# Pacing the embedding-row gathers on the GpSimd queue in a raw Bass field-interaction and top-MLP kernel

A Trainium2 kernel in raw Bass, reviewed for correctness before it was run.

## The reference

~~~python
import numpy as np
import jax
import jax.numpy as jnp
def _softmax(x, axis=-1):
    return jax.nn.softmax(x, axis=axis)
def _gelu(x):
    return jax.nn.gelu(x, approximate=True)
def _silu(x):
    return jax.nn.silu(x)
def _sigmoid(x):
    return jax.nn.sigmoid(x)
def _layernorm(x, axis=-1, eps=1e-05):
    m = jnp.mean(x, axis=axis, keepdims=True)
    v = jnp.var(x, axis=axis, keepdims=True)
    return (x - m) / jnp.sqrt(v + eps)
def _scatter_add(tgt, idx, src, axis=0):
    return tgt.at[idx].add(src)
def _segment_sum(src, seg, n):
    return jax.ops.segment_sum(src, seg, n)
kernel_name = 'mk_dlrm_tower_d1_rec_r8_5889e6'
def setup_inputs(seed: int=0):
    np.random.seed(seed)
    _w = jnp.asarray
    def _rec_inputs():
        import jax
        import jax.numpy as jnp
        _tk = jax.random.key(seed)
        dense_ctx = jax.random.normal(jax.random.fold_in(_tk, 190), (512, 16), jnp.float32)
        ids = jnp.stack([jax.random.randint(jax.random.fold_in(_tk, 200 + f), (512,), 0, v, jnp.int32) for f, v in enumerate([1250, 1250, 12500, 1250, 12500, 1250, 12500, 1250, 1000, 12500, 125000, 1250, 1250, 12500, 12500, 125000, 1250, 1000, 1250, 125000, 1250, 1000, 1250, 12500, 1250, 1250, 1250, 1250, 1250, 1250, 1250, 1250])], axis=1)
        tbl_0 = 0.05 * jax.random.normal(jax.random.fold_in(_tk, 500 + 0), (1250, 64), jnp.float32)
        tbl_1 = 0.05 * jax.random.normal(jax.random.fold_in(_tk, 500 + 1), (1250, 64), jnp.float32)
        tbl_2 = 0.05 * jax.random.normal(jax.random.fold_in(_tk, 500 + 2), (12500, 64), jnp.float32)
        tbl_3 = 0.05 * jax.random.normal(jax.random.fold_in(_tk, 500 + 3), (1250, 64), jnp.float32)
        tbl_4 = 0.05 * jax.random.normal(jax.random.fold_in(_tk, 500 + 4), (12500, 64), jnp.float32)
        tbl_5 = 0.05 * jax.random.normal(jax.random.fold_in(_tk, 500 + 5), (1250, 64), jnp.float32)
        tbl_6 = 0.05 * jax.random.normal(jax.random.fold_in(_tk, 500 + 6), (12500, 64), jnp.float32)
        tbl_7 = 0.05 * jax.random.normal(jax.random.fold_in(_tk, 500 + 7), (1250, 64), jnp.float32)
        tbl_8 = 0.05 * jax.random.normal(jax.random.fold_in(_tk, 500 + 8), (1000, 64), jnp.float32)
        tbl_9 = 0.05 * jax.random.normal(jax.random.fold_in(_tk, 500 + 9), (12500, 64), jnp.float32)
        tbl_10 = 0.05 * jax.random.normal(jax.random.fold_in(_tk, 500 + 10), (125000, 64), jnp.float32)
        tbl_11 = 0.05 * jax.random.normal(jax.random.fold_in(_tk, 500 + 11), (1250, 64), jnp.float32)
        tbl_12 = 0.05 * jax.random.normal(jax.random.fold_in(_tk, 500 + 12), (1250, 64), jnp.float32)
        tbl_13 = 0.05 * jax.random.normal(jax.random.fold_in(_tk, 500 + 13), (12500, 64), jnp.float32)
        tbl_14 = 0.05 * jax.random.normal(jax.random.fold_in(_tk, 500 + 14), (12500, 64), jnp.float32)
        tbl_15 = 0.05 * jax.random.normal(jax.random.fold_in(_tk, 500 + 15), (125000, 64), jnp.float32)
        tbl_16 = 0.05 * jax.random.normal(jax.random.fold_in(_tk, 500 + 16), (1250, 64), jnp.float32)
        tbl_17 = 0.05 * jax.random.normal(jax.random.fold_in(_tk, 500 + 17), (1000, 64), jnp.float32)
        tbl_18 = 0.05 * jax.random.normal(jax.random.fold_in(_tk, 500 + 18), (1250, 64), jnp.float32)
        tbl_19 = 0.05 * jax.random.normal(jax.random.fold_in(_tk, 500 + 19), (125000, 64), jnp.float32)
        tbl_20 = 0.05 * jax.random.normal(jax.random.fold_in(_tk, 500 + 20), (1250, 64), jnp.float32)
        tbl_21 = 0.05 * jax.random.normal(jax.random.fold_in(_tk, 500 + 21), (1000, 64), jnp.float32)
        tbl_22 = 0.05 * jax.random.normal(jax.random.fold_in(_tk, 500 + 22), (1250, 64), jnp.float32)
        tbl_23 = 0.05 * jax.random.normal(jax.random.fold_in(_tk, 500 + 23), (12500, 64), jnp.float32)
        tbl_24 = 0.05 * jax.random.normal(jax.random.fold_in(_tk, 500 + 24), (1250, 64), jnp.float32)
        tbl_25 = 0.05 * jax.random.normal(jax.random.fold_in(_tk, 500 + 25), (1250, 64), jnp.float32)
        tbl_26 = 0.05 * jax.random.normal(jax.random.fold_in(_tk, 500 + 26), (1250, 64), jnp.float32)
        tbl_27 = 0.05 * jax.random.normal(jax.random.fold_in(_tk, 500 + 27), (1250, 64), jnp.float32)
        tbl_28 = 0.05 * jax.random.normal(jax.random.fold_in(_tk, 500 + 28), (1250, 64), jnp.float32)
        tbl_29 = 0.05 * jax.random.normal(jax.random.fold_in(_tk, 500 + 29), (1250, 64), jnp.float32)
        tbl_30 = 0.05 * jax.random.normal(jax.random.fold_in(_tk, 500 + 30), (1250, 64), jnp.float32)
        tbl_31 = 0.05 * jax.random.normal(jax.random.fold_in(_tk, 500 + 31), (1250, 64), jnp.float32)
        _rk = jax.random.fold_in(_tk, 7)
        W_top1 = 0.0606339 * jax.random.normal(jax.random.fold_in(_tk, 801), (272, 512), jnp.float32)
        W_top2 = 0.0441942 * jax.random.normal(jax.random.fold_in(_tk, 802), (512, 256), jnp.float32)
        W_top3 = 0.0625 * jax.random.normal(jax.random.fold_in(_tk, 803), (256, 1), jnp.float32)
        b_top1 = jnp.zeros((512,), jnp.float32)
        b_top2 = jnp.zeros((256,), jnp.float32)
        return (dense_ctx, ids, tbl_0, tbl_1, tbl_2, tbl_3, tbl_4, tbl_5, tbl_6, tbl_7, tbl_8, tbl_9, tbl_10, tbl_11, tbl_12, tbl_13, tbl_14, tbl_15, tbl_16, tbl_17, tbl_18, tbl_19, tbl_20, tbl_21, tbl_22, tbl_23, tbl_24, tbl_25, tbl_26, tbl_27, tbl_28, tbl_29, tbl_30, tbl_31, W_top1, b_top1, W_top2, b_top2, W_top3)
    dense_ctx, ids, tbl_0, tbl_1, tbl_2, tbl_3, tbl_4, tbl_5, tbl_6, tbl_7, tbl_8, tbl_9, tbl_10, tbl_11, tbl_12, tbl_13, tbl_14, tbl_15, tbl_16, tbl_17, tbl_18, tbl_19, tbl_20, tbl_21, tbl_22, tbl_23, tbl_24, tbl_25, tbl_26, tbl_27, tbl_28, tbl_29, tbl_30, tbl_31, W_top1, b_top1, W_top2, b_top2, W_top3 = _rec_inputs()
    def _L0_rec_setup():
        import jax, jax.numpy as jnp
        import numpy as np
        EMB_DIM = 64
        NUM_FIELDS = 32
        NUM_PAIRS = NUM_FIELDS * (NUM_FIELDS - 1) // 2
        D1 = 256
        BATCH = 256
        key = jax.random.key(seed)
        k1, k2, k3 = jax.random.split(key, 3)
        feat_emb = jax.random.normal(k1, (BATCH, NUM_FIELDS, EMB_DIM), dtype=jnp.float32)
        lim_k = float(np.sqrt(6.0 / (EMB_DIM + EMB_DIM)))
        kernel = jax.random.uniform(k2, (EMB_DIM, NUM_PAIRS, EMB_DIM), minval=-lim_k, maxval=lim_k, dtype=jnp.float32)
        lim_w = float(np.sqrt(6.0 / (NUM_PAIRS + D1)))
        W = jax.random.uniform(k3, (D1, NUM_PAIRS), minval=-lim_w, maxval=lim_w, dtype=jnp.float32)
        b = jnp.zeros((D1,), dtype=jnp.float32)
        return {'feat_emb': feat_emb, 'kernel': kernel, 'W': W, 'b': b}
    _L0_rec_all = _L0_rec_setup()
    _L0_rec_in = {k: v for k, v in _L0_rec_all.items() if k in ('kernel', 'W', 'b')}
    del _L0_rec_all
    return {'dense_ctx': dense_ctx, 'ids': ids, 'tbl_0': tbl_0, 'tbl_1': tbl_1, 'tbl_2': tbl_2, 'tbl_3': tbl_3, 'tbl_4': tbl_4, 'tbl_5': tbl_5, 'tbl_6': tbl_6, 'tbl_7': tbl_7, 'tbl_8': tbl_8, 'tbl_9': tbl_9, 'tbl_10': tbl_10, 'tbl_11': tbl_11, 'tbl_12': tbl_12, 'tbl_13': tbl_13, 'tbl_14': tbl_14, 'tbl_15': tbl_15, 'tbl_16': tbl_16, 'tbl_17': tbl_17, 'tbl_18': tbl_18, 'tbl_19': tbl_19, 'tbl_20': tbl_20, 'tbl_21': tbl_21, 'tbl_22': tbl_22, 'tbl_23': tbl_23, 'tbl_24': tbl_24, 'tbl_25': tbl_25, 'tbl_26': tbl_26, 'tbl_27': tbl_27, 'tbl_28': tbl_28, 'tbl_29': tbl_29, 'tbl_30': tbl_30, 'tbl_31': tbl_31, 'W_top1': W_top1, 'b_top1': b_top1, 'W_top2': W_top2, 'b_top2': b_top2, 'W_top3': W_top3, 'L0_rec_kernel': _L0_rec_in['kernel'], 'L0_rec_W': _L0_rec_in['W'], 'L0_rec_b': _L0_rec_in['b']}
def reference(dense_ctx, ids, tbl_0, tbl_1, tbl_2, tbl_3, tbl_4, tbl_5, tbl_6, tbl_7, tbl_8, tbl_9, tbl_10, tbl_11, tbl_12, tbl_13, tbl_14, tbl_15, tbl_16, tbl_17, tbl_18, tbl_19, tbl_20, tbl_21, tbl_22, tbl_23, tbl_24, tbl_25, tbl_26, tbl_27, tbl_28, tbl_29, tbl_30, tbl_31, W_top1, b_top1, W_top2, b_top2, W_top3, L0_rec_kernel, L0_rec_W, L0_rec_b):
    import jax
    import jax.numpy as jnp
    def _L0_rec_ref(feat_emb, kernel, W, b):
        import jax, jax.numpy as jnp
        import numpy as np
        EMB_DIM = 64
        NUM_FIELDS = 32
        NUM_PAIRS = NUM_FIELDS * (NUM_FIELDS - 1) // 2
        D1 = 256
        BATCH = 256
        num_fields = feat_emb.shape[1]
        rows, cols = np.triu_indices(num_fields, k=1)
        p = feat_emb[:, rows, :]
        q = feat_emb[:, cols, :]
        pij = jnp.einsum('bpe,dpe,bpd->bp', p, kernel, q)
        return pij @ W.T + b
    e = jnp.stack([tbl_0[ids[:, 0]], tbl_1[ids[:, 1]], tbl_2[ids[:, 2]], tbl_3[ids[:, 3]], tbl_4[ids[:, 4]], tbl_5[ids[:, 5]], tbl_6[ids[:, 6]], tbl_7[ids[:, 7]], tbl_8[ids[:, 8]], tbl_9[ids[:, 9]], tbl_10[ids[:, 10]], tbl_11[ids[:, 11]], tbl_12[ids[:, 12]], tbl_13[ids[:, 13]], tbl_14[ids[:, 14]], tbl_15[ids[:, 15]], tbl_16[ids[:, 16]], tbl_17[ids[:, 17]], tbl_18[ids[:, 18]], tbl_19[ids[:, 19]], tbl_20[ids[:, 20]], tbl_21[ids[:, 21]], tbl_22[ids[:, 22]], tbl_23[ids[:, 23]], tbl_24[ids[:, 24]], tbl_25[ids[:, 25]], tbl_26[ids[:, 26]], tbl_27[ids[:, 27]], tbl_28[ids[:, 28]], tbl_29[ids[:, 29]], tbl_30[ids[:, 30]], tbl_31[ids[:, 31]]], axis=1)
    z = _L0_rec_ref(e, L0_rec_kernel, L0_rec_W, L0_rec_b)
    z = z.reshape(z.shape[0], -1)
    h = jnp.concatenate([z, dense_ctx], axis=1)
    h = jnp.maximum(h @ W_top1 + b_top1, 0.0)
    h = jnp.maximum(h @ W_top2 + b_top2, 0.0)
    y = h @ W_top3
    return y
_drawn_inputs = setup_inputs
def setup_inputs(seed=0):
    import zlib
    import numpy as np
    out = dict(_drawn_inputs(seed))
    spreads = {'b_top1': (0.0, 0.1), 'b_top2': (0.0, 0.1), 'L0_rec_b': (0.0, 0.1)}
    factors = {'tbl_0': 3.544,
     'tbl_1': 3.084,
     'tbl_2': 3.098,
     'tbl_3': 3.146,
     'tbl_4': 3.324,
     'tbl_5': 3.166,
     'tbl_6': 3.274,
     'tbl_7': 3.158,
     'tbl_8': 3.543,
     'tbl_9': 3.114,
     'tbl_10': 3.307,
     'tbl_11': 3.13,
     'tbl_12': 3.101,
     'tbl_13': 3.432,
     'tbl_14': 3.234,
     'tbl_15': 3.398,
     'tbl_16': 3.589,
     'tbl_17': 3.242,
     'tbl_18': 3.342,
     'tbl_19': 3.062,
     'tbl_20': 3.251,
     'tbl_21': 3.523,
     'tbl_22': 3.643,
     'tbl_23': 2.97,
     'tbl_24': 3.563,
     'tbl_25': 3.021,
     'tbl_26': 3.108,
     'tbl_27': 3.375,
     'tbl_28': 3.229,
     'tbl_29': 3.384,
     'tbl_30': 3.373,
     'tbl_31': 3.405}
    for name, (base, spread) in spreads.items():
        noise = np.random.default_rng([zlib.crc32(name.encode()), seed]).standard_normal(out[name].shape)
        drawn = base * np.exp(spread * noise) if base else spread * noise
        out[name] = jnp.asarray(drawn.astype(out[name].dtype))
    for name, factor in factors.items():
        out[name] = (out[name] * factor).astype(out[name].dtype)
    return out
~~~

## The kernel before

This version passed the check below.

~~~python
from contextlib import ExitStack
import concourse.bass as bass
from concourse import mybir
F32 = mybir.dt.float32
U32 = mybir.dt.uint32
I32 = mybir.dt.int32
ALU = mybir.AluOpType
ACT = mybir.ActivationFunctionType
P = 128
BATCH = 512
FIELDS = 32
EMB = 64
D1 = 256
CTX = 16
H1, H2 = 512, 256
BT = BATCH // P
CHUNKS = FIELDS // 2
SET = 4
FIRST_FIELDS = [8, 17]
FIELD = FIRST_FIELDS + [f for f in range(FIELDS) if f not in FIRST_FIELDS]
V_ROWS = 125
PER = 8
RUN = 4
IOTA = 10
OH_RING = 8
GROUP = []
for c in range(CHUNKS):
    across = [(c, False, [[(i, 2 * c), (i, 2 * c + 1)] for i in (2 * a, 2 * a + 1)]) for a in range(c)]
    within = [(c, True, [[(2 * a + 1, 2 * a), (2 * a + 2, 2 * a + 3)] for a in (c - 3, c - 1)])] if c % SET == SET - 1 else []
    at = (1 - len(GROUP)) % RUN
    GROUP += across[:at] + within + across[at:]
GROUPS = len(GROUP)
NT = 2 * GROUPS
WITHIN = [g for g in range(GROUPS) if GROUP[g][1]]
FIRST_GROUP = [min(g for g in range(GROUPS) if GROUP[g][0] == c) if c else 0 for c in range(CHUNKS)]
BLOCK, BLOCK_OF = [], []
for g, (_, within, tiles) in enumerate(GROUP):
    BLOCK_OF.append(len(BLOCK))
    if within:
        BLOCK.append(((2 * g + 1, (1, ), tiles[1][1][0]), (2 * g, (0, ), tiles[0][0][0])))
        BLOCK.append(((2 * g, (1, ), tiles[0][1][0]), (2 * g + 1, (0, ), tiles[1][0][0])))
    else:
        BLOCK.append(((2 * g, (0, 1), tiles[0][0][0]), (2 * g + 1, (0, 1), tiles[1][0][0])))
BLOCKS = len(BLOCK)
KS = 8
SLICES = BLOCKS // KS
MATRICES = [BLOCK[s * KS + k][half] for s in range(SLICES) for half in range(2) for k in range(KS)]
NM = len(MATRICES)
FIRST_CHUNK = [min(GROUP[g][0] for g in range(GROUPS) if BLOCK_OF[g] >= s * KS) for s in range(SLICES)]
COLS = 4
SLOTS = 16
WINS = -(-NT // (COLS * SLOTS))
REDUCES = NT // COLS
CTX_ROWS = 96
K_EARLY = 4
DMA_ROWS = 112
T_RING = 3
PROD_RING = RUN + 2
G_RING = 8
LEAD = 3
HALF = BATCH // 2
def pair_index(i, j):
    return i * FIELDS - i * (i + 1) // 2 + (j - i - 1)
def reduced_after(g):
    return range(max(0, (g - RUN - 1) // 2), (g - 1) // 2) if g % RUN == 1 else range(0)
def plan():
    steps, chunks = [], 0
    for g in range(GROUPS):
        while chunks < CHUNKS and (chunks < 2 or g >= FIRST_GROUP[chunks] - min(LEAD, (chunks - 1) // 2)):
            steps.append(("fill", chunks))
            chunks += 1
        steps.append(("group", g))
    return steps
def build(nc, ids, ids_t, iota, pick, tables, kern, w_pairs, b_int, ctx_rows, w_ctx_rows, w1, b1, w2, b2, w3, ident, selector, out):
    steps = plan()
    with ExitStack() as ctx:
        def sb(name, shape, dt=F32):
            return ctx.enter_context(nc.sbuf_tensor(name, shape, dt))
        def sem(name):
            return ctx.enter_context(nc.semaphore(name))
        ids_sb = sb("ids_sb", [P, BT, FIELDS], U32)
        ids_bc = sb("ids_bc", [P, 2, BATCH], I32)
        iota_sb = sb("iota_sb", list(iota.shape))
        table_sb = sb("table_sb", [V_ROWS, 2, PER, EMB])
        one_hot = sb("one_hot", [V_ROWS, OH_RING, BATCH])
        gathered = sb("gathered", [P, G_RING, BT, 2 * EMB])
        x_sb = sb("x_sb", [P, CHUNKS, BATCH])
        own_sb = sb("own_sb", [P, SET // 2, BATCH])
        k_sb = sb("k_sb", [P, BLOCKS, P])
        prod = sb("prod", [P, PROD_RING, 2, BATCH])
        pair_sums = sb("pair_sums", [P, WINS, BATCH])
        ident_sb = sb("ident_sb", [P, P])
        sel_sb = sb("sel_sb", [P, 2 * 32 - 2])
        w_pairs_sb = sb("w_pairs_sb", [P, WINS, D1])
        ctx_sb = sb("ctx_sb", [P, BATCH])
        w_ctx_sb = sb("w_ctx_sb", [P, H1])
        w1_sb = sb("w1_sb", [P, D1 // P, H1])
        w2_sb = sb("w2_sb", [P, H1 // P, H2])
        w3_sb = sb("w3_sb", [P, H2 // P])
        w3_wide = sb("w3_wide", [P, H2 // P, 32])
        b_int_sb = sb("b_int_sb", [P, D1 // P])
        b1_sb = sb("b1_sb", [P, H1 // P])
        b2_sb = sb("b2_sb", [P, H2 // P])
        y_sb = sb("y_sb", [P, P])
        z_sb = own_sb[:, 0:2]
        h1_sb = prod[:, 0:2].rearrange("p a b n -> p (a b) n")
        h2_sb = prod[:, 2]
        t_ps = ctx.enter_context(nc.psum_tensor("t_ps", [P, T_RING, 2, BATCH], F32))
        tp_ps = ctx.enter_context(nc.psum_tensor("tp_ps", [P, BATCH], F32))
        sum_ps = ctx.enter_context(nc.psum_tensor("sum_ps", [P, BATCH], F32))
        z_ps = [tp_ps[:], t_ps[:, (GROUPS - 3) % T_RING, 1, :]]
        y_ps = t_ps[:, (GROUPS - 3) % T_RING, 0, 0:P]
        h1_ps = [t_ps[:, g % T_RING, h, :] for g in (GROUPS - 2, GROUPS - 1) for h in range(2)]
        h2_ps = [[bank[:, 0:HALF] for bank in banks] for banks in ((sum_ps, tp_ps), h1_ps[0:2])]
        ids_in = sem("ids_in")
        iota_in = sem("iota_in")
        picks_in = [sem(f"picks_in{f}") for f in range(2)]
        ident_in = sem("ident_in")
        late_in = sem("late_in")
        w3_cleared = sem("w3_cleared")
        w3_ready = sem("w3_ready")
        k_in = [sem(f"k_in{s}") for s in range(SLICES)]
        rows_in = [sem(f"rows_in{r}") for r in range(G_RING)]
        one_hot_ready = sem("one_hot_ready")
        one_hot_used = sem("one_hot_used")
        filled = sem("filled")
        x_ready = sem("x_ready")
        t_ready = sem("t_ready")
        prod_ready = sem("prod_ready")
        prod_used = sem("prod_used")
        window_kept = sem("window_kept")
        z_done = sem("z_done")
        z_kept_a = sem("z_kept_a")
        z_kept_v = sem("z_kept_v")
        h1_done = sem("h1_done")
        h1_kept_a = sem("h1_kept_a")
        h1_kept_v = sem("h1_kept_v")
        h2_done = sem("h2_done")
        h2_kept_a = sem("h2_kept_a")
        h2_kept_v = sem("h2_kept_v")
        y_done = sem("y_done")
        y_kept = sem("y_kept")
        stored = sem("stored")
        block = ctx.enter_context(nc.Block())
        LATE = [(w_pairs_sb[:], w_pairs), (w1_sb[:], w1[0:D1].rearrange("(k p) n -> p k n", p=P)),
                (w2_sb[:], w2.rearrange("(k p) n -> p k n", p=P)), (ctx_sb[0:CTX_ROWS], ctx_rows),
                (ctx_sb[CTX_ROWS:CTX_ROWS + CTX], ctx_rows[0:CTX]), (w_ctx_sb[0:CTX_ROWS], w_ctx_rows),
                (w_ctx_sb[CTX_ROWS:CTX_ROWS + CTX], w_ctx_rows[0:CTX]),
                (w3_sb[:], w3), (b_int_sb[:], b_int), (b1_sb[:], b1), (b2_sb[:], b2)]
        n_late = 16 * len(LATE)
        @block.sync
        def _(sp):
            sp.dma_start(ids_sb[:], ids.bitcast(U32).rearrange("(t p) f -> p t f", p=P)).then_inc(ids_in, 16)
            for f in range(2):
                field = FIRST_FIELDS[f]
                sp.dma_start(ids_bc[:, f, :], ids_t[field:field + 1, :].broadcast_to([P, BATCH])).then_inc(picks_in[f], 16)
            sp.dma_start(ident_sb[:], ident).then_inc(ident_in, 16)
            sp.dma_start(sel_sb[:], selector).then_inc(ident_in, 16)
            for s in range(SLICES):
                if s == 1:
                    sp.wait_ge(one_hot_ready, 2 * PER)
                if s == K_EARLY:
                    sp.wait_ge(filled, 3)
                    for dst, src in LATE:
                        sp.dma_start(dst, src).then_inc(late_in, 16)
                if s >= K_EARLY:
                    sp.wait_ge(filled, max(1, FIRST_CHUNK[s] - 3))
                for half in range(2):
                    n = (2 * s + half) * KS * P
                    sp.dma_start(k_sb[half * EMB:(half + 1) * EMB, KS * s:KS * (s + 1), :].rearrange("p g m -> p (g m)"),
                                 kern[:, n:n + KS * P]).then_inc(k_in[s], 16)
            sp.wait_ge(y_kept, 1)
            sp.dma_start(out.rearrange("(t n) a -> t (n a)", t=BT), y_sb[::32, :]).then_inc(stored, 16)
            sp.wait_ge(stored, 16)
        @block.gpsimd
        def _(pool):
            pool.memset(w3_wide[:], 0.0).then_inc(w3_cleared, 1)
            pool.wait_ge(ids_in, 16)
            for n in range(CHUNKS - 1):
                if n >= G_RING:
                    pool.wait_ge(filled, n - G_RING + 2)
                for f in range(2):
                    field = FIELD[2 * (n + 1) + f]
                    for t in range(BT):
                        pool.indirect_dma_start(
                            gathered[:, n % G_RING, t, f * EMB:(f + 1) * EMB], None, tables[field],
                            bass.IndirectOffsetOnAxis(ap=ids_sb[:, t, field:field + 1], axis=0),
                        ).then_inc(rows_in[n % G_RING], 16)
        @block.tensor
        def _(pe):
            def pick_rows():
                for r in range(PER):
                    for f in range(2):
                        pe.wait_ge(one_hot_ready, 2 * r + f + 1)
                        mm = pe.matmul(tp_ps[f * EMB:(f + 1) * EMB, :], table_sb[:, f, r, :],
                                       one_hot[:, (2 * r + f) % OH_RING, :], start=(r == 0), stop=(r == PER - 1))
                        mm.then_inc(filled if 2 * r + f == 2 * PER - 1 else one_hot_used, 1)
            def turn(c):
                n = c - 1
                if n == 0:
                    pe.wait_ge(ident_in, 32)
                pe.wait_ge(x_ready, 2 * c)
                pe.wait_ge(rows_in[n % G_RING], 2 * BT * 16 * (n // G_RING + 1))
                for t in range(BT):
                    mm = pe.transpose(tp_ps[:, t * P:(t + 1) * P], gathered[:, n % G_RING, t], ident_sb[:])
                mm.then_inc(filled, 1)
            def products(g):
                c, within, tiles = GROUP[g]
                k = BLOCK_OF[g]
                for s in range(SLICES):
                    if k <= s * KS < k + 1 + within:
                        pe.wait_ge(k_in[s], 32)
                if g >= T_RING:
                    pe.wait_ge(prod_ready, g - T_RING + 1)
                if g == FIRST_GROUP[c]:
                    pe.wait_ge(x_ready, 2 * (c + 1))
                t = t_ps[:, g % T_RING]
                low, high = slice(0, EMB), slice(EMB, P)
                if not within:
                    a = tiles[0][0][0] // 2
                    pe.matmul(t[:, 0, :], k_sb[low, k, :], x_sb[low, a, :], start=True, stop=True)
                    pe.matmul(t[:, 1, :], k_sb[high, k, :], x_sb[high, a, :], start=True, stop=True).then_inc(t_ready, 1)
                    return
                a = c - SET + 1
                pe.matmul(t[low, 0, :], k_sb[high, k, low], x_sb[high, a, :], start=True, stop=True)
                pe.matmul(t[high, 1, :], k_sb[low, k, high], x_sb[low, a + 3, :], start=True, stop=True)
                for q in reduced_after(g):
                    reduce(q)
                pe.matmul(t[low, 1, :], k_sb[high, k + 1, low], x_sb[high, a + 2, :], start=True, stop=True)
                pe.matmul(t[high, 0, :], k_sb[low, k + 1, high], x_sb[low, a + 1, :], start=True,
                          stop=True).then_inc(t_ready, 1)
            def reduce(q):
                w, k = q // SLOTS, q % SLOTS
                pe.wait_ge(prod_ready, 2 * q + 2)
                if k == 0 and w >= 1:
                    pe.wait_ge(window_kept, w)
                for j in range(COLS):
                    t = COLS * q + j
                    mm = pe.matmul(sum_ps[32 * j:32 * j + 32, :], sel_sb[:, 30 - 2 * k:62 - 2 * k],
                                   prod[:, (t // 2) % PROD_RING, t % 2, :], start=(k == 0),
                                   stop=(k == SLOTS - 1 or q == REDUCES - 1), tile_position=(0, 32 * j))
                mm.then_inc(prod_used, 1)
            def z_of(m, wins):
                for w in wins:
                    mm = pe.matmul(z_ps[m], w_pairs_sb[:, w, m * P:(m + 1) * P], pair_sums[:, w, :],
                                   start=(w == 0), stop=(w == WINS - 1))
                return mm
            for kind, n in steps:
                if kind == "fill":
                    if n:
                        turn(n)
                    else:
                        pick_rows()
                else:
                    products(n)
                    for q in reduced_after(n) if n not in WITHIN else ():
                        reduce(q)
            pe.wait_ge(late_in, n_late)
            pe.wait_ge(window_kept, WINS - 1)
            z_of(0, range(WINS - 1))
            pe.wait_ge(prod_ready, GROUPS - 2)
            z_of(1, range(WINS - 1))
            for q in range(REDUCES - RUN // 2, REDUCES):
                reduce(q)
            for n in range(H1 // P):
                rows = slice(32 * n, 32 * n + CTX)
                pe.matmul(h1_ps[n], w_ctx_sb[rows, n * P:(n + 1) * P], ctx_sb[rows, :], start=True, stop=False)
            pe.wait_ge(window_kept, WINS)
            for m in range(2):
                z_of(m, [WINS - 1]).then_inc(z_done, 1)
            for m in range(2):
                pe.wait_ge((z_kept_a, z_kept_v)[m], 1)
                for n in range(H1 // P):
                    mm = pe.matmul(h1_ps[n], w1_sb[:, m, n * P:(n + 1) * P], z_sb[:, m, :], start=False, stop=(m == 1))
                    if m == 1:
                        mm.then_inc(h1_done, 1)
            for half in range(2):
                part = slice(half * HALF, (half + 1) * HALF)
                for m in range(H1 // P):
                    if half == 0:
                        pe.wait_ge((h1_kept_a, h1_kept_v)[m % 2], m // 2 + 1)
                    for n in range(H2 // P):
                        mm = pe.matmul(h2_ps[half][n], w2_sb[:, m, n * P:(n + 1) * P], h1_sb[:, m, part],
                                       start=(m == 0), stop=(m == H1 // P - 1))
                        if m == H1 // P - 1:
                            mm.then_inc(h2_done, 1)
            pe.wait_ge(w3_ready, 1)
            for half in range(2):
                pe.wait_ge(h2_kept_a, half + 1)
                pe.wait_ge(h2_kept_v, half + 1)
                for m in range(H2 // P):
                    for t in (2 * half, 2 * half + 1):
                        mm = pe.matmul(y_ps[32 * t:32 * t + 32, :], w3_wide[:, m, :], h2_sb[:, m, t * P:(t + 1) * P],
                                       start=(m == 0), stop=(m == H2 // P - 1), tile_position=(0, 32 * t))
            mm.then_inc(y_done, 1)
        @block.scalar
        def _(act):
            for rows in (slice(0, DMA_ROWS), slice(DMA_ROWS, V_ROWS)):
                act.dma_start(iota_sb[rows], iota[rows]).then_inc(iota_in, 16)
            for f in range(2):
                table = tables[FIRST_FIELDS[f]].rearrange("(p r) e -> p (r e)", r=PER)
                for rows in (slice(0, DMA_ROWS), slice(DMA_ROWS, V_ROWS)):
                    act.dma_start(table_sb[rows, f].rearrange("p r e -> p (r e)"), table[rows]).then_inc(picks_in[f], 16)
            def keep_window(w):
                act.wait_ge(prod_used, min(SLOTS * (w + 1), REDUCES))
                act.copy(pair_sums[:, w, :], sum_ps[:]).then_inc(window_kept, 1)
            for kind, n in steps:
                if kind == "fill":
                    act.wait_ge(filled, n + 1)
                    act.copy(x_sb[:, n, :], tp_ps[:]).then_inc(x_ready, 1)
                    rows = slice(n % 2 * EMB, (n % 2 + 1) * EMB)
                    if n >= SET and n % SET == 0:
                        act.wait_ge(prod_ready, WITHIN[n // SET - 1] + 1)
                    act.copy(own_sb[rows, n % SET // 2, :], tp_ps[rows, :]).then_inc(x_ready, 1)
                else:
                    for q in reduced_after(n):
                        if q % SLOTS == SLOTS - 1:
                            keep_window(q // SLOTS)
            keep_window(WINS - 1)
            act.wait_ge(late_in, n_late)
            act.wait_ge(w3_cleared, 1)
            act.copy(w3_wide[:, :, 0:1], w3_sb[:].rearrange("p (m a) -> p m a", a=1)).then_inc(w3_ready, 1)
            act.wait_ge(z_done, 1)
            act.activation(z_sb[:, 0, :], z_ps[0], ACT.Identity, bias=b_int_sb[:, 0:1]).then_inc(z_kept_a, 1)
            for m in (0, 2):
                act.wait_ge(h1_done, m + 1)
                act.activation(h1_sb[:, m, :], h1_ps[m], ACT.Relu, bias=b1_sb[:, m:m + 1]).then_inc(h1_kept_a, 1)
            for half in range(2):
                part = slice(half * HALF, (half + 1) * HALF)
                act.wait_ge(h2_done, 2 * half + 1)
                act.activation(h2_sb[:, 0, part], h2_ps[half][0], ACT.Relu, bias=b2_sb[:, 0:1]).then_inc(h2_kept_a, 1)
            act.wait_ge(y_done, 1)
            act.copy(y_sb[:], y_ps).then_inc(y_kept, 1)
        @block.vector
        def _(dve):
            dve.wait_ge(iota_in, 32)
            for n in range(2 * PER):
                r, f = n // 2, n % 2
                if r == 0:
                    dve.wait_ge(picks_in[f], 48)
                if n >= OH_RING:
                    dve.wait_ge(one_hot_used, n - OH_RING + 1)
                dve.tensor_scalar(one_hot[:, n % OH_RING, :], ids_bc[0:V_ROWS, f, :], iota_sb[:, IOTA + r:IOTA + r + 1], None,
                                  ALU.is_equal).then_inc(one_hot_ready, 1)
            for g in range(GROUPS):
                c, within, _ = GROUP[g]
                dve.wait_ge(t_ready, g + 1)
                if g >= PROD_RING:
                    dve.wait_ge(prod_used, (g - PROD_RING) // 2 + 1)
                if within:
                    dve.wait_ge(x_ready, 2 * (c + 1))
                    q = own_sb[:]
                else:
                    dve.wait_ge(x_ready, 2 * c + 1)
                    q = x_sb[:, c:c + 1, :].broadcast_to([P, 2, BATCH])
                dve.tensor_tensor(prod[:, g % PROD_RING], t_ps[:, g % T_RING], q, ALU.mult).then_inc(prod_ready, 1)
            dve.wait_ge(late_in, n_late)
            dve.wait_ge(z_done, 2)
            dve.tensor_scalar(z_sb[:, 1, :], z_ps[1], b_int_sb[:, 1:2], None, ALU.add).then_inc(z_kept_v, 1)
            for m in (1, 3):
                dve.wait_ge(h1_done, m + 1)
                dve.tensor_scalar(h1_sb[:, m, :], h1_ps[m], b1_sb[:, m:m + 1], 0.0, ALU.add, ALU.max).then_inc(h1_kept_v, 1)
            for half in range(2):
                part = slice(half * HALF, (half + 1) * HALF)
                dve.wait_ge(h2_done, 2 * half + 2)
                dve.tensor_scalar(h2_sb[:, 1, part], h2_ps[half][1], b2_sb[:, 1:2], 0.0, ALU.add, ALU.max).then_inc(h2_kept_v, 1)
def kernel(**inputs):
    import numpy as np
    import concourse.bacc as bacc
    from concourse.bass_utils import run_bass_kernel_spmd
    kern = np.asarray(inputs["L0_rec_kernel"])
    w = np.asarray(inputs["L0_rec_W"])
    matrices = np.zeros((EMB, NM, 2, EMB), kern.dtype)
    for m, (t, halves, i) in enumerate(MATRICES):
        for h in halves:
            _, j = GROUP[t // 2][2][t % 2][h]
            a, b = FIELD[i], FIELD[j]
            pair = pair_index(min(a, b), max(a, b))
            matrices[:, m, h, :] = kern[:, pair, :].T if a < b else kern[:, pair, :]
    w_pairs = np.zeros((P, WINS, D1), w.dtype)
    for t in range(NT):
        for h in range(2):
            a, b = sorted(FIELD[i] for i in GROUP[t // 2][2][t % 2][h])
            q, k = t // COLS, t // COLS % SLOTS
            w_pairs[32 * (t % COLS) + 2 * k + h, q // SLOTS, :] = w[:, pair_index(a, b)]
    def three_times(rows):
        out = np.zeros((CTX_ROWS, rows.shape[1]), rows.dtype)
        for k in range(3):
            out[32 * k:32 * k + CTX] = rows
        return out
    selector = np.zeros((P, 62), np.float32)
    selector[0:EMB, 30] = 1
    selector[EMB:P, 31] = 1
    row_numbers = [np.arange(V_ROWS)[:, None] * per + np.arange(per) for per in (10, 8)]
    pick = np.zeros((P, 3 * EMB), np.float32)
    pick[np.arange(P), EMB + np.arange(P) % EMB] = 1
    arrays = {
        "ids_t": np.asarray(inputs["ids"]).T,
        "iota": np.concatenate(row_numbers, axis=1).astype(np.float32),
        "pick": pick,
        "ids": np.asarray(inputs["ids"]),
        **{f"tbl_{f}": np.asarray(inputs[f"tbl_{f}"]) for f in range(FIELDS)},
        "kern": matrices.reshape(EMB, NM * P),
        "w_pairs": w_pairs,
        "b_int": np.asarray(inputs["L0_rec_b"]).reshape(-1, P).T,
        "ctx_rows": three_times(np.asarray(inputs["dense_ctx"]).T),
        "w_ctx_rows": three_times(np.asarray(inputs["W_top1"])[D1:]),
        "w1": np.asarray(inputs["W_top1"]),
        "b1": np.asarray(inputs["b_top1"]).reshape(-1, P).T,
        "w2": np.asarray(inputs["W_top2"]),
        "b2": np.asarray(inputs["b_top2"]).reshape(-1, P).T,
        "w3": np.asarray(inputs["W_top3"]).reshape(-1, P).T,
        "ident": np.eye(P, dtype=np.float32),
        "selector": selector,
    }
    nc = bacc.Bacc("TRN2", target_bir_lowering=False, num_devices=1)
    arrays = {f"in_{name}": np.ascontiguousarray(a) for name, a in arrays.items()}
    aps = {name[3:]: nc.dram_tensor(name, a.shape, mybir.dt.from_np(a.dtype), kind="ExternalInput").ap()
           for name, a in arrays.items()}
    tables = [aps.pop(f"tbl_{f}") for f in range(FIELDS)]
    out = nc.dram_tensor("out_y", (BATCH, 1), F32, kind="ExternalOutput").ap()
    build(nc, tables=tables, out=out, **aps)
    return run_bass_kernel_spmd(nc, [arrays], core_ids=[0]).results[0]["out_y"]
~~~

## The change

The kernel gathers 30 of the 32 embedding fields with indirect DMAs issued from GpSimd, eight per chunk, while the tensor engine forms pairwise products from chunks already turned. The change gives GpSimd a short piece of its own work after each indirect DMA: a memset of a private 192-column scratch tile, `rest_sb`. This spaces out the gathers without touching any data the kernel uses. Ring depths, semaphores and the order of the gathers stay as they were.

~~~diff
--- before.py
+++ after.py
@@ -57,8 +57,9 @@
 T_RING = 3
 PROD_RING = RUN + 2
 G_RING = 8
 LEAD = 3
+REST = 192
 HALF = BATCH // 2
 def pair_index(i, j):
     return i * FIELDS - i * (i + 1) // 2 + (j - i - 1)
 def reduced_after(g):
@@ -97,8 +98,9 @@
         w1_sb = sb("w1_sb", [P, D1 // P, H1])
         w2_sb = sb("w2_sb", [P, H1 // P, H2])
         w3_sb = sb("w3_sb", [P, H2 // P])
         w3_wide = sb("w3_wide", [P, H2 // P, 32])
+        rest_sb = sb("rest_sb", [P, REST])
         b_int_sb = sb("b_int_sb", [P, D1 // P])
         b1_sb = sb("b1_sb", [P, H1 // P])
         b2_sb = sb("b2_sb", [P, H2 // P])
         y_sb = sb("y_sb", [P, P])
@@ -185,8 +187,9 @@
                         pool.indirect_dma_start(
                             gathered[:, n % G_RING, t, f * EMB:(f + 1) * EMB], None, tables[field],
                             bass.IndirectOffsetOnAxis(ap=ids_sb[:, t, field:field + 1], axis=0),
                         ).then_inc(rows_in[n % G_RING], 16)
+                        pool.memset(rest_sb[:], 0.0)
         @block.tensor
         def _(pe):
             def pick_rows():
                 for r in range(PER):
~~~

## The check

The check is the build for the chip, then a run in the instruction-level simulator with its race detector on. The run must end, and the outputs must be finite and agree with the reference within bounds. The ways it can end:

A. it passes
B. a data race: two accesses to the same memory (SBUF, PSUM or DRAM) that nothing orders, a PSUM bank conflict among them
C. a semaphore race: a wait that different increments can meet, or an increment or clear that is not ordered with a wait and can change what the wait sees
D. deadlock or hang: instructions wait on each other for ever, whether the build finds the cycle, the simulator stops, or the run times out
E. NaN or inf turns up in an output or on the way
F. wrong values: finite, but they differ from the reference by more than the check allows
G. a read of memory that was never written or still holds another tile's data, or an access out of bounds
H. the build refuses the kernel: no space, an operand or instruction that the hardware rules do not allow, or a check of the builder such as low-precision accumulation
I. the chip stops the program with an error

## The review, before the run

The change adds one SBUF tensor, `rest_sb = sb("rest_sb", [P, REST])`, and one instruction, `pool.memset(rest_sb[:], 0.0)`, inside the `t` loop. The loop runs 15 chunks × 2 fields × 4 batch tiles, so there are 120 gathers and 120 memsets.

**Least trusted place: `rest_sb` against itself.** All 120 memsets write the same bytes, carry no `then_inc`, and for `n < G_RING` no wait separates them. Only GpSimd program order lies between two of them.
- No other engine or DMA reads or writes the tile, so a race could only be write against write on one queue.
- The Trainium skill's GPSIMD Engine Reference says consecutive Pool instructions do not synchronise the eight cores. Its hazard is a core reading partitions that a different core wrote.
- Here each memset covers the same 128 partitions, so core k rewrites its own 16 partitions each time, in queue order, with the same zero. No stale read exists.
- A detector that demanded a semaphore between any two overlapping writes of one engine would still report it. The previous version gives no direct evidence: its non-PE rewrites, such as `prod` and `own_sb`, all sit behind a semaphore chain.

**Semaphore counts.** The memset increments nothing, and `.then_inc(rows_in[n % G_RING], 16)` stays on the indirect DMA.
- Each ring use still adds 8 × 16 = 128, which matches `2 * BT * 16 * (n // G_RING + 1)`.
- `w3_cleared` is still raised once, by the earlier memset of `w3_wide`.

**Ring reuse.** At chunk `n >= 8`, Pool waits for `filled >= n - 6`.
- Slot `n % 8` was last read by `turn(n - 7)`.
- That turn raises `filled` to n − 6, so the slot is free. Slower gathers do not change this.
- Increments on one `rows_in` from successive uses cannot mix, because PE consumed the earlier use first.

**Deadlock.** The memset waits on nothing. Pool still depends only on `ids_in` and `filled`, and PE only sees `rows_in` later. SP's waits on `filled` for kernel slices may be met later, but no cycle is added. Contention with VectorE for the shared SBUF port delays work and does not block it for ever.

**Gather inputs.** `ids_sb` is loaded behind `pool.wait_ge(ids_in, 16)`, and the memset touches neither `ids_sb` nor `gathered`.

**Space.** GROUPS = 124, BLOCKS = 128 and WINS = 4. The largest tiles per partition are `k_sb` 65,536 B, `x_sb` 32,768, `prod` 24,576, `one_hot` 16,384 and `gathered` 16,384. All tensors together came to about 194,700 B. `rest_sb` adds 768 B, giving about 195,400 B before padding. The skill's SBUF page gives about 208 KiB usable, so it fits.

**Operand rules.** A float32 memset of an SBUF tile on GpSimd is already used for `w3_wide`. PSUM is not involved, and the tile's start is 4-byte aligned because every tensor has a 4-byte dtype.

**Other buffers.** Adding the tile moves the addresses of `b_int_sb`, `b1_sb`, `b2_sb` and `y_sb`. All four are reached through their own handles, so nothing depends on the old positions.

**Numerics and uninitialised reads.** No value on the path to `out` changes. `rest_sb` is never read. The DMA, matmul and activation operands are identical to the version that passed.

The only open question is how strictly same-queue overwrites are judged. An in-order engine rewriting its own private scratch, partition for partition, should count as ordered.

Chances: A 60%, B 34%, C 1%, D 1%, E 0.5%, F 0.5%, G 0.5%, H 2%, I 0.5%.

Forecast: A.

## The result

The version failed with a data race.

~~~text
RaceCondition: Single-core race (core 0)
WRITE(rest_sb) without proper synchronization with prior op WRITE(rest_sb) which is Pool instruction #7, but this WRITE is only synchronized with Pool instructions through #4.
Prior Instruction I-124 :  PL Memset out=[dt.float32@rest_sb_set:[[192, 128], [1, 192]]] mode=Const constant=0 
Current Instruction I-128 :  PL Memset out=[dt.float32@rest_sb_set:[[192, 128], [1, 192]]] mode=Const constant=0 
~~~

## The repair

A later version passed the same check. Against the failing version:

~~~diff
--- before.py
+++ after.py
@@ -125,6 +125,7 @@
         rows_in = [sem(f"rows_in{r}") for r in range(G_RING)]
         one_hot_ready = sem("one_hot_ready")
         one_hot_used = sem("one_hot_used")
+        rested = sem("rested")
         filled = sem("filled")
         x_ready = sem("x_ready")
         t_ready = sem("t_ready")
@@ -184,11 +185,14 @@
                 for f in range(2):
                     field = FIELD[2 * (n + 1) + f]
                     for t in range(BT):
+                        k = (2 * n + f) * BT + t
                         pool.indirect_dma_start(
                             gathered[:, n % G_RING, t, f * EMB:(f + 1) * EMB], None, tables[field],
                             bass.IndirectOffsetOnAxis(ap=ids_sb[:, t, field:field + 1], axis=0),
                         ).then_inc(rows_in[n % G_RING], 16)
-                        pool.memset(rest_sb[:], 0.0)
+                        if k:
+                            pool.wait_ge(rested, k)
+                        pool.memset(rest_sb[:], 0.0).then_inc(rested, 1)
         @block.tensor
         def _(pe):
             def pick_rows():
~~~

## Which parts matter

Each of these was run through the same check:

- only the part of the repair at lines 128 to 128 (from `filled = sem("filled")`) of the failing version: failed with a data race, as before
- only the part of the repair at lines 187 to 187 (from `pool.indirect_dma_start(`) of the failing version: failed with a data race, as before
- the repair without its part at lines 191 to 191 (from `pool.memset(rest_sb[:], 0.0)`) of the failing version: failed with a data race, as before

## Why

The fault is the added line `pool.memset(rest_sb[:], 0.0)` inside the `t` loop. It runs 15 × 2 × 4 = 120 times, each time writes the whole of `rest_sb`, and carries no `then_inc`. No wait in this version names its completion, and nothing but the order of the Pool queue stands between one memset and the next.

The report names exactly that. Prior I-124 and current I-128 are both Pool memsets with the same output, all 128 partitions by 192 elements of `rest_sb`. The later write is "only synchronized with Pool instructions through #4", and the earlier one is "Pool instruction #7". The detector did not take Pool program order as synchronisation between these two writes.

The only waits on Pool in the failing version are `pool.wait_ge(ids_in, 16)` and, for `n >= G_RING`, the wait on `filled`. The first `filled` wait comes at n = 8, after 8 × 8 = 64 gathers and 64 memsets. If each memset counts as one Pool instruction, #7 lies long before it. The wait on `ids_in` is met by a DMA from SP that depends on nothing Pool did. The increments on `rows_in` belong to the gathers, and Pool never waits on them.

The repair adds a semaphore `rested`, a counter `k = (2 * n + f) * BT + t`, and a wait and an increment around the memset. The counter runs 0 to 119 without a gap, since (2 × 14 + 1) × 4 + 3 = 119. Memset k raises `rested` by 1, and before memset k with k ≥ 1 Pool waits for `rested` to reach k. At that point exactly k memsets have been issued, so the wait passes only when all of them are complete. Each overwrite is then ordered after the one before it. The first memset skips the wait because there is nothing to wait for.

The runs of parts place the cure in the part at line 191, which holds the wait and the `then_inc`. The declaration of `rested` alone failed with a data race as before, and so did the line computing `k` alone. With both present but the part at line 191 left out, the race was still reported. Those two lines only supply the names that the part at line 191 uses. The wait and the increment were not run separately. By the code, an increment without a wait orders nothing, and a wait without an increment would never be met (both not run).

This is a real ordering and does not merely hide the accesses from the detector. Since `rest_sb` is never read and every write is the same zero, it changes no result. Dropping the memset would remove the pair of writes as well; the version before the change, which has no such memset, passed.

The printed evidence does not settle how the detector numbers Pool instructions, or why the later memset counted as synchronised through #4 and not through some other number. It also does not show whether the gathers are paced as intended, before or after the repair.

## On a chip

Probably only the checker objects: every write stores the same zero in a tile that nothing reads, so no order of the writes can change the output. This rests on the code and on the Trainium skill's GPSIMD Engine Reference, by which each core serves its own 16 partitions of every Pool instruction; no run on a chip is shown.

## The review in hindsight

The review named the right place, said that the memsets "carry no `then_inc`" with no wait between them for `n < G_RING`, and gave B 34%, but forecast A. The step that went wrong is "An in-order engine rewriting its own private scratch, partition for partition, should count as ordered." It assumed that the detector accepts Pool queue order for a write over a write, and no line had shown that.

It also put harm in place of ordering. "No stale read exists" is true, but the report is about overlapping accesses without synchronisation, and identical values did not excuse them.

The evidence at hand did not support that step. The review itself noted that the non-PE rewrites in the passing version, such as `prod` and `own_sb`, all sit behind a semaphore chain, so that version offered no case of the detector accepting an unguarded rewrite outside PE. The GPSIMD page it cited also says that completion gates only what waits on an instruction's semaphore, and this memset had no semaphore to wait on. Its checks of counts, ring reuse and space were not contradicted by any run.

## What to carry to other kernels

When an instruction outside PE that writes a fixed buffer is added inside a loop in raw Bass, treat its own next trip as a second writer and find the wait or explicit drain that orders the two. In this check, Pool queue order did not count for two memsets of one tile, although the values were identical and nothing read them. Under this check dummy or pacing work that rewrites a buffer needs an ordering between its writes as much as work whose result is used.
